# A change to a kernel

A Trainium2 kernel in raw Bass. Each change is traced through the code before it is run; then its result is given, and at the end why.

## The inputs

The reference program's inputs, by name, type and shape:

~~~text
x: float32 [625, 512]
src: int32 [10000]
dst: int32 [10000]
edge_type_3: int32 [10000]
edge_weight1: float32 [10000, 1]
node_type_3: int32 [625]
L0_gnn_W_rel: float32 [3, 512, 512]
L0_gnn_b_rel: float32 [3, 512]
L0_gnn_W_self: float32 [3, 512, 512]
L0_gnn_b_self: float32 [3, 512]
L1_gnn_W_l: float32 [3, 512, 512]
L1_gnn_W_r: float32 [3, 512, 512]
L1_gnn_b: float32 [3, 512]
L1_gnn_ln_g: float32 [3, 512]
L1_gnn_ln_b: float32 [3, 512]
L2_gnn_eps: float32 [4]
L2_gnn_We: float32 [4, 1, 512]
L2_gnn_be: float32 [4, 512]
L2_gnn_W1: float32 [4, 512, 512]
L2_gnn_b1: float32 [4, 512]
L2_gnn_gamma: float32 [4, 512]
L2_gnn_beta: float32 [4, 512]
L2_gnn_W2: float32 [4, 512, 512]
L2_gnn_b2: float32 [4, 512]
L3_gnn_W_l: float32 [512, 512]
L3_gnn_W_r: float32 [512, 512]
L3_gnn_b: float32 [512]
~~~

## The kernel

This version passes the check below. Parts that the changes do not touch are left out, as marked.

~~~python
from contextlib import ExitStack
import numpy as np
import concourse.bass as bass
from concourse import mybir
ALU = mybir.AluOpType
ACT = mybir.ActivationFunctionType
AX_X = mybir.AxisListType.X
F32 = mybir.dt.float32
BF16 = mybir.dt.bfloat16
F16 = mybir.dt.float16
F32R = mybir.dt.float32r
I32 = mybir.dt.int32
P = 128
N = 625
D = 512
E = 10000
NT = -(-N // P)
NP = NT * P
KT = D // P
EP = 125
EC = E // EP
R = N // NT
ND = R + 1
C2 = N + 1
HC = (312, 314)
NB = NT * NT
TE = (E + NT * (P - 1)) // P
TF = -(-(E - NB * (P - 1)) // P)
TL = TE - TF
SG = 10
# ... lines 31 to 36 left out
MR = 4
QR = 10
NREC = 4
PK = 5
NW = -(-TE // PK)
NREL = 3
NL1 = 3
NL2 = 4
ZR = 5
SR = 3
SK = 4
LAG = 3
EARLY = 10
HI, LO = 0, 1
THREE = ((HI, HI), (HI, LO), (LO, HI))
LN_EPS = 1e-5
RBANK = (5, 6, 0, 1, 2, 3, 4, 5, 6, 0, 1, 2, 3, 4, 5)
FIRST = (1, 2, 4, 6, 8)
SECOND = (3, 5, 7, 9, 10)
HJOBS = ((0, 0), (1, 0), (0, 1), (1, 1), (2, 0), (2, 1), (3, 0), (3, 1))
HBANKS = (0, 1, 2, 3, 4, 7, 5, 6)
# ... lines 58 to 60 left out
NROW = 22
# ... lines 62 to 64 left out
APAD = -(-NT * N // 8) * 8
# ... lines 66 to 69 left out
ORDER = [*range(LEAD)]
# ... lines 71 to 75 left out
SETS = (TL + 1) // 2
ADDS = TL // 2
# ... lines 78 to 82 left out
        self.eng, self.sem, self.n = eng, sem, 0
    def link(self, ins):
        self.n += 1
        ins.then_inc(self.sem, 1)
        self.eng.wait_ge(self.sem, self.n)
def build(nc, x, src, dst, etype, ew, ntype, weights, b_rel, b_self, b1_l1, ln_g, ln_b,
          eps, we, be, cols, b2, b3, out):
    rw_d = nc.dram_tensor("rows_split", (2, NROW, D), F32).ap()
    xr_d = nc.dram_tensor("rel_rows", (NREL * N, D), F32).ap()
# ... lines 92 to 97 stand in the diff
            return ctx.enter_context(nc.sbuf_tensor(name, shape, dt))
        def sem(name):
            return ctx.enter_context(nc.semaphore(name))
        def region(name, nbytes):
            ctx.enter_context(nc.sbuf_tensor(name, [P, nbytes // 4], F32))
            return nc.sbuf_base - nbytes
        def at(base, off, name, shape, dt=F32):
            return nc.alloc_sbuf_tensor_at(name, shape, dt, offset=base + off)
        B = sb("block_in", [P, NT, D])
        X = sb("x_cur", [P, NT, D])
        h_at = region("work_region", NT * D * 4)
        H = at(h_at, 0, "work", [P, NT, D])
        tr_sl = at(h_at, 0, "tr_sl", [TF, P])
        tr_w = at(h_at, 4 * P, "tr_w", [TF, 2, P], F32R)
        W = [sb(f"w{i}", [P, 2, KT, D], F32R) for i in range(2)]
        WS = sb("w_stage", [P, KT, D])
        z_at = region("z_region", ZR * 2 * D * 4)
        XT = at(z_at, 0, "xT", [P, 2, KT, C2], F32R)
        Z = at(z_at, 0, "z_parts", [P, ZR, 2, D], F32R)
        g_at = region("g_region", 2 * NT * D * 4)
        XS = at(g_at, 0, "x_parts", [P, 2, NT, D], F32R)
# ... lines 119 to 177 left out
        AT = at(a_at, 0, "adjT", [P, 2, APAD], F32R)[:, :, 0:NT * N].rearrange("p a (s n) -> p a s n", s=NT)
        SD = at(a_at, 0, "onehot_dst_b", [P, 2, CG, P], BF16)
        SDL = at(a_at, 4 * CG * P, "onehot_dst_rest", [P, 2, CL, P], BF16)
        assert 4 * P * (CG + CL) <= APAD * 4
        TC = at(a_at, APAD * 4, "counts", [P, NT, N])
        YB = at(a_at, 0, "rel_rows_out", [P, 2 * NT, D])
        l_at = region("l_region", 52224)
        L = at(l_at, 0, "gather_lhs", [P, TF, P], F32R)
# ... lines 186 to 189 left out
        SS = at(l_at, 0, "onehot_src_b", [P, 2, CG, P], BF16)
        SSL = at(l_at, 4 * CG * P, "onehot_src_rest", [P, 2, CL, NT * P], BF16)
        M = at(l_at, 0, "gathered_parts", [P, MR, 2, D], F32R)
        g_off = 4 * CG * P + 4 * CL * NT * P
        G = [at(l_at, g_off + 2048 * i, f"gathered{i}", [P, D]) for i in range(13)]
        G += [at(g_at, 2048 * i, f"gathered{13 + i}", [P, D]) for i in range(GR - 13)]
        assert MR * 4096 <= g_off and g_off + 2048 * 13 <= 52224 and TF * P * 4 + 2048 * (QR + 1) <= 52224
        OHL = at(l_at, 0, "slot_low", [EP, 2, SG, P], F32R)
        EQ = at(l_at, 10240, "slot_high", [EP, 2, SG, TE])
        RH = [at(l_at, 16896 + 13312 * i, f"slot_recs{i}", [EP, SG, NREC, TE], F32R) for i in range(2)]
        oh = at(l_at, 0, "oh", [EP, NB, EC])
        run = at(l_at, 8192, "run", [EP, NB, EC])
        ext = at(l_at, 16384, "picked", [EP, 2, NB, EC])
# ... lines 203 to 221 stand in the diff
        ident = sb("ident", [P, P])
# ... lines 223 to 229 stand in the diff
        zero = sb("zero", [P, P], BF16)
# ... lines 231 to 236 stand in the diff
        eps1 = sb("eps1", [P, NL2])
        colt = sb("colt", [P, 3, NL2, KT])
        st = sb("st", [P, 2 * NT, 2, 6])
        mv = sb("mv", [P, 2 * NT, 2])
        sd = sb("sd", [P, 2 * NT])
        rstd = sb("rstd", [P, 2 * NT])
        sc = sb("sc", [P, 2, KT])
        msc = sb("msc", [P, KT])
        HR = H[:, :, :].rearrange("p t d -> p (t d)")[:, 0:KT * C2].rearrange("p (k n) -> p k n", k=KT)
        ps = ctx.enter_context(nc.psum_tensor("ps", [P, 8, D], F32))
        psf = ps[:, :, :].rearrange("p a n -> p (a n)")
# ... lines 248 to 260 left out
        z_done = sem("z_done")
# ... lines 262 to 304 left out
        y_hi = sem("y_hi")
        y_out = sem("y_out")
        bself_in = sem("b_self_in")
        bias_in = [sem(f"bias{i}_in") for i in range(2)]
        row_in = sem("ln_rows_in")
        tr_done = sem("tr_done")
        tr_hi = sem("tr_hi")
# ... lines 312 to 320 stand in the diff
        x_made = sem("x_made")
        b_made = sem("b_made")
        sum_made = sem("sum_made")
        xs_hi = sem("xs_hi")
# ... lines 325 to 332 left out
        q_add = sem("queue_rows_added")
        web_in = sem("we_rows_in")
        beb_in = sem("be_rows_in")
        q_set = sem("queue_rows_set")
# ... lines 337 to 351 left out
        sg_out = sem("sg_out")
# ... lines 353 to 356 left out
        TR_L1 = [NT + NT * l for l in range(NL1)]
        TR_L2 = [NT + NT * NL1 + NT * l for l in range(NL2)]
        TR_L3 = NT + NT * NL1 + NT * NL2
        Y_L1 = [NT * l for l in range(NL1 + 1)]
        XM_L1 = [NT * l for l in range(NL1)]
        XM_L3 = NT * (NL1 + 1)
        WJ_L1 = [6, 8, 10, 20]
# ... lines 364 to 369 stand in the diff
            return ps[:, k, :].rearrange("p (b n) -> p b n", n=P)[:, 0:PIECES[k], 0:R]
        def columns(bank):
            return ps[:, bank, 0:KT * R].rearrange("p (k m) -> p k m", m=R)
        block = ctx.enter_context(nc.Block())
        def wpieces(j):
            return KT * (j + 1)
        @block.sync
        def _(sp):
            def w_load(j):
                if j:
# ... lines 380 to 386 stand in the diff
            def xs_row_load(l):
                for a in (HI, LO):
                    for q, row in ((R, WE + l), (R + 1, WE + l), (R + 2, BE + l)):
                        sp.dma_start(XS[q:q + 1, a, :, :].bitcast(F32),
                                     rw_d[a:a + 1, row:row + 1, :].broadcast_to([1, NT, D])).then_inc(xs_rows, 16)
            def web_load(l):
                sp.dma_start(WEB[:, :], we[l:l + 1, :].broadcast_to([P, D])).then_inc(web_in, 16)
            def beb_load(l):
                sp.dma_start(BEB[:, :], be[l:l + 1, :].broadcast_to([P, D])).then_inc(beb_in, 16)
            def node_rows(l):
                for n in range(NT):
                    sp.wait_ge(xb_made, NT * l + n + 1)
                    for lo, hi in ROWS:
                        sp.dma_start(xb_d[n * R + lo:n * R + hi, :], H[lo:hi, n, :]).then_inc(xb_out, 16)
# ... lines 401 to 409 left out
            sp.dma_start(eps1[:, :], eps.broadcast_to([P, NL2])).then_inc(small_in, 16)
            sp.dma_start(colt[:, :, :, :], cols).then_inc(small_in, 16)
            sp.wait_ge(rows_split, 1)
            sp.dma_start(rw_d[HI, :, :], RWH.bitcast(F32)).then_inc(rows_out, 16)
            sp.dma_start(rw_d[LO, :, :], RWL.bitcast(F32)).then_inc(rows_out, 16)
            sp.wait_ge(rows_out, 32)
            sp.dma_start(BREL[:, :, :].bitcast(F32), rw_d[:, B_REL:B_REL + NREL, :]).then_inc(brel_in, 16)
# ... lines 417 to 447 left out
            sp.wait_ge(m_free, TE)
            for c in range(LCH):
                sp.dma_start(L0[:, c, :], sl_d[:, c * LW:(c + 1) * LW].broadcast_to([P, LW])).then_inc(l_raw, 16)
            w_load(9)
# ... lines 452 to 458 stand in the diff
            ln_load(2)
            bias_load(3, B2)
            w_load(12)
# ... lines 462 to 467 stand in the diff
                sp.wait_ge(s_out[i], 16 * (NG // SR))
            def s_load(l, g):
                if g >= SR:
                    sp.wait_ge(z_free, l * TE + SK * (g - SR + 1))
# ... lines 472 to 479 left out
            for l in range(NL2):
                if l == 0:
                    sp.wait_ge(o_done, NT * NL1)
# ... lines 483 to 491 left out
                if l < NL2 - 1:
                    for g in range(SR):
                        s_load(l + 1, g)
                    sp.wait_ge(q_set, SETS * (l + 1))
                    sp.wait_ge(q_add, ADDS * (l + 1))
                    web_load(l + 1)
# ... lines 498 to 503 stand in the diff
                sp.dma_start(out[n * R:(n + 1) * R, :], H[0:R, n, :]).then_inc(o_out, 16)
            sp.wait_ge(o_out, 16 * NT)
        @block.gpsimd
        def _(gp):
# ... lines 508 to 510 left out
            gp.memset(ident[:, :], 0.0).then_inc(tri0, 1)
            gp.memset(pone[:, :], 1.0).then_inc(tri0, 1)
            gp.memset(ones[:, :], 1.0).then_inc(consts, 1)
            gp.memset(onef[:, :], 1.0).then_inc(consts, 1)
# ... lines 515 to 531 left out
            def w_low(j, k):
                gp.wait_ge(w_hi, KT * j + k + 1)
                gp.tensor_tensor(W[j % 2][:, LO, k, :], WS[:, k, :], W[j % 2][:, HI, k, :].bitcast(F32),
                                 ALU.subtract).then_inc(w_split, 1)
# ... lines 536 to 561 left out
            def queue_rows(l, k):
                row = bass.IndirectOffsetOnAxis(ap=srci[:, k:k + 1], axis=0)
# ... lines 564 to 571 left out
            for l in range(NL2):
                gp.wait_ge(beb_in, 16 * (l + 1))
                for n in range(NT):
# ... lines 575 to 578 left out
                    gp.tensor_tensor(H[0:R, n, :], X[0:R, n, :], BEB[0:R, :], ALU.add).then_inc(xb_made, 1)
# ... lines 580 to 585 left out
        def _(pe):
            def transposes(bank, rows):
                for k in range(KT):
                    mm = pe.transpose(ps[:, bank, k * R:(k + 1) * R], rows[:, k * P:(k + 1) * P], ident[0:R, 0:R])
                mm.then_inc(tr_done, 1)
            def natural(bank, lt, w, n, first=True, last=True, fresh=None):
                for k in range(KT):
                    if fresh is not None:
                        pe.wait_ge(w_split, wpieces(fresh - 1) + k + 1)
                    for a, b in THREE:
                        mm = pe.matmul(ps[0:R, bank, :], lt[:, a, k, n * R:(n + 1) * R], w[:, b, k, :],
                                       start=first and k == 0 and (a, b) == THREE[0],
                                       stop=last and k == KT - 1 and (a, b) == THREE[-1])
                return mm
# ... lines 600 to 602 left out
            def word(which, i):
                reg = words[i % 2]
                pe.reg_load(reg, packed[0:1, which, i:i + 1])
                return pe.snap(reg)
            def field(w, shift, mask, top):
                return nc.s_assert_within(pe.snap((w >> shift) & mask), 0, top,
                                          skip_runtime_bounds_check_because="packed on the chip from bucket numbers")
            def rest_word(i):
                pe.reg_load(rest_reg, packed[0:1, 1, i:i + 1])
                return pe.snap(rest_reg)
# ... lines 613 to 619 stand in the diff
            pe.matmul(ps[:, 7, NB:2 * NB], ones[:, :], run[:, :, EC - 1], start=True, stop=True).then_inc(pre_made, 1)
            pe.wait_ge(x_in, 16 * len(ROWS))
            for n in range(NT):
                transposes(n, B[0:R, n, :])
            def rel_tile(r, n):
                q = NT * r + n
                bank = RBANK[q]
# ... lines 627 to 633 left out
                pe.matmul(ps[0:R, bank, :], one2[:, 0:R], BREL[:, r, :], start=False, stop=True).then_inc(y_done, 1)
            def slot_group(g):
                pe.wait_ge(so_val, g + 1)
                pe.wait_ge(so_w, g + 1)
                for c in range(SG):
                    mm = pe.matmul(ps[:, 7, 0:NREC * TE], OHL[:, g % 2, c, :],
                                   RH[g % 2][:, c, :, :].rearrange("p a t -> p (a t)"),
                                   start=g == 0 and c == 0, stop=g == NSG - 1 and c == SG - 1)
                mm.then_inc(so_used, 1)
            for n in range(NT):
                rel_tile(0, n)
            for g in range(NSG):
                rel_tile(1 + g // NT, g % NT)
                slot_group(g)
                if g == 4:
# ... lines 649 to 651 left out
                    pe.transpose(ps[0:1, 6, P:2 * P], bt[:, 1:2], ident[:, :]).then_inc(bt_tr, 1)
# ... lines 653 to 656 left out
            for n in range(NT):
                mm = pe.transpose(ps[0:NREL, 4, n * R:(n + 1) * R] if n < 4 else ps[0:NREL, 3, 0:R],
# ... lines 659 to 669 left out
            for g in range(NCF):
                pe.wait_ge(cnt_made, g + 1)
                for k in range(CG):
                    t = g * CG + k
                    if t % PK == 0:
                        wd = word(0, t // PK)
                    b = field(wd, 6 * (t % PK), 31, NB - 1)
                    mm = pe.matmul(psf[:, bass.ds(b * P, P)], SS[:, g % 2, k, :], SD[:, g % 2, k, :],
                                   start=False, stop=False, skip_group_check=True)
                mm.then_inc(c_used, 1)
            for t in range(TF, TE):
# ... lines 681 to 683 left out
                if t == TF or t % PK == 0:
                    wd = word(1, t // PK)
                d = field(wd, 6 * (t % PK), 7, NT - 1)
                for b in range(NT):
                    mm = pe.matmul(psf[:, bass.ds(d * P + b * NT * P, P)], SSL[:, g % 2, k, b * P:(b + 1) * P],
# ... lines 689 to 691 left out
            for b in range(7):
                mm = zeros(b, False)
            mm.then_inc(c_done, 1)
            def fill(j):
# ... lines 696 to 702 left out
                for a, b in THREE:
                    mm = pe.matmul(ps[0:R, 5 + i % 3, :], XT[:, a, k, n * R:(n + 1) * R], W[(NREL + t) % 2][:, b, k, :],
                                   start=k == 0 and (a, b) == THREE[0], stop=k == KT - 1 and (a, b) == THREE[-1])
                if k == KT - 1:
                    mm.then_inc(self_done, 1)
# ... lines 708 to 713 left out
            for i, t in enumerate(ORDER):
                if t < TF:
                    if t % PK == 0:
                        wd = word(1, t // PK)
# ... lines 718 to 725 left out
                for a in (HI, LO):
                    mm = pe.matmul(ps[0:R, d, :], S[:, i // SK % SR, i % SK, :], M[:, i % MR, a, :],
                                   start=False, stop=False, skip_group_check=True)
                mm.then_inc(m_free, 1)
# ... lines 730 to 733 left out
            pe.wait_ge(bself_in, 16)
            for n in range(NT):
                for a in (HI, LO):
                    mm = pe.matmul(ps[0:R, n, :], TYP[:, n * R:(n + 1) * R], BSELF[:, a, :],
# ... lines 738 to 778 stand in the diff
                x_tile(l, 3)
                y_tile(l, 1)
                x_tile(l, 4)
                y_tile(l, 2)
                y_tile(l, 3)
# ... lines 784 to 789 stand in the diff
                        x_tile(l + 1, n - 2)
            for n in range(3):
                x_tile(0, n)
            for l in range(NL1):
                mean_layer(l, l < NL1 - 1)
            pe.wait_ge(l_rows, 16 * LCH)
            pe.wait_ge(l_set, LCH)
            for l in range(NL2):
                pe.wait_ge(xs_made, NT * (l + 1))
                pe.wait_ge(xs_rows, 96 * (l + 1))
                for i in range(TE + LAG):
                    t = ORDER[i] if i < TE else TE
                    if t < TF:
                        if t % PK == 0:
                            old, wd = wd if t else None, word(1, t // PK)
# ... lines 805 to 807 left out
                        for a in (HI, LO):
                            mm = pe.matmul(ps[:, 5 + t % 3, :], L[:, t, :], XS[:, a, bass.ds(s, 1), :],
                                           start=a == HI, stop=a == LO)
                        mm.then_inc(gat_done, 1)
# ... lines 812 to 816 left out
                    if i >= LAG:
# ... lines 818 to 824 left out
                        else:
                            last = max(t for t in ORDER[:min(i, TE - 1) + 1] if t < TF)
# ... lines 827 to 830 left out
                        for a in (HI, LO):
                            mm = pe.matmul(ps[0:R, d, :], S[:, j // SK % SR, j % SK, :], Z[:, g % ZR, a, :],
                                           start=False, stop=False, skip_group_check=True)
                        mm.then_inc(z_free, 1)
# ... lines 835 to 840 left out
                for i, (o, h) in enumerate(HJOBS):
# ... lines 842 to 845 left out
                    for k in range(KT):
                        for a, b in THREE:
                            mm = pe.matmul(ps[:, HBANKS[i], 0:HC[h]], W[0][:, a, k, o * P:(o + 1) * P],
                                           GT[:, b, k, HC[0] * h:HC[0] * h + HC[h]],
                                           start=k == 0 and (a, b) == THREE[0],
# ... lines 851 to 857 stand in the diff
                for group in KGROUPS:
                    for n in range(NT):
                        for k in group:
                            if n == 0:
                                pe.wait_ge(ht_out, l * KT + k + 1)
                            for a, b in THREE:
                                mm = pe.matmul(ps[0:R, n, :], XT[:, a, k, n * R:(n + 1) * R], W[1][:, b, k, :],
                                               start=False, stop=k == KT - 1 and (a, b) == THREE[-1])
                        if k == KT - 1:
                            mm.then_inc(w2_done, 1)
# ... lines 868 to 871 left out
        def _(act):
            def tr_high(bank, to, n, count):
                act.wait_ge(tr_done, count)
                nc.scalar.copy(to[:, HI, :, n * R:(n + 1) * R], columns(bank)).then_inc(tr_hi, 1)
            def w_high(j, k):
                act.wait_ge(ws_in, 16 * (j + 1))
                nc.scalar.copy(W[j % 2][:, HI, k, :], WS[:, k, :]).then_inc(w_hi, 1)
# ... lines 879 to 887 stand in the diff
                nc.scalar.activation(to, rows, ACT.Identity, bias=nmr[0:R, n:n + 1], scale=rstd[0:R, n:n + 1])\
# ... lines 889 to 895 stand in the diff
                tr_high(n, XT, n, n + 1)
            act.wait_ge(rows_in, 16 * 7)
            nc.scalar.copy(RWH, RW).then_inc(rows_hi, 1)
            w_highs(0)
            def rel_copy(r, n):
                q = NT * r + n
                act.wait_ge(y_done, q + 1)
                to = YB[0:R, q, :] if r < 2 else X[0:R, n, :]
                nc.scalar.copy(to, ps[0:R, RBANK[q], :]).then_inc(yb_out, 1)
            def slot_weights(g):
                act.wait_ge(so_made, g + 1)
                for a in ((HI, LO) if g % 2 else (LO,)):
                    for c in range(SG):
                        ins = nc.scalar.activation(RH[g % 2][:, c, 2 + a, :], EQ[:, g % 2, c, :], ACT.Copy,
                                                   scale=wparts[:, a, g * SG + c:g * SG + c + 1].bitcast(F32))
# ... lines 911 to 926 left out
            nc.scalar.copy(TYP[:, 4 * R:N], ps[0:NREL, 3, 0:R]).then_inc(typ_out, 1)
            act.wait_ge(rec_tr, 1)
            nc.scalar.copy(tr_sl[:, :], ps[0:TF, 7, 0:P])
            nc.scalar.copy(tr_w[:, HI, :], ps[0:TF, 7, P:2 * P]).then_inc(rec_rows, 1)
# ... lines 931 to 933 left out
            for k in range(4):
                nc.scalar.copy(TCB[:, 4 * k:4 * k + PIECES[k], :], counted(k)).then_inc(c_out, 1)
            for t in range(TE):
# ... lines 937 to 939 left out
                nc.scalar.copy(M[:, t % MR, HI, :], G[t % GR][:, :]).then_inc(m_hi, 1)
# ... lines 941 to 953 left out
                if t in range(W6_AT, W6_AT + 8, 2):
                    w_high(6, (t - W6_AT) // 2)
            for n in range(NT + 1):
                if n < NT:
# ... lines 958 to 963 stand in the diff
            w_highs(7)
            def queue_set(l, k):
                if k == 0:
                    act.wait_ge(web_in, 16 * (l + 1))
                if k >= QR:
                    act.wait_ge(z_made, l * TE + STEP[TF + k - QR] + 1)
                nc.scalar.activation(Q[k % QR][:, :], WEB[:, :], ACT.Copy, scale=wt[:, TF + k:TF + k + 1])\
                    .then_inc(q_set, 1)
            def mean_parts(l):
                y_high(5, 0, Y_L1[l] + 1)
                tr_high(3, XT, 3, TR_MEAN[l] + 4)
                y_high(6, 1, Y_L1[l] + 2)
                tr_high(4, XT, 4, TR_MEAN[l] + 5)
                y_high(7, 2, Y_L1[l] + 3)
                y_high(5, 3, Y_L1[l] + 4)
                y_high(6, 4, Y_L1[l] + 5)
            for l in range(NL1):
# ... lines 981 to 1007 stand in the diff
                    normal(H[0:R, n, :], ps[0:R, n, :], n, NT * NL1 + FIRST[n], h_made)
                if 1 <= n <= NT:
                    root(NT + n - 1, NT * NL1 + SECOND[n - 1])
            act.wait_ge(x_made, NT * (NL1 + 1))
            act.wait_ge(o_done, NT * NL1)
            for n in range(NT):
                nc.scalar.copy(XS[0:R, HI, n, :], X[0:R, n, :]).then_inc(xs_hi, 1)
            for n in range(NT):
                nc.scalar.copy(B[0:R, n, :], X[0:R, n, :]).then_inc(b_made, 1)
            for l in range(NL2):
                k = EARLY
                for i, t in enumerate(ORDER):
# ... lines 1020 to 1023 left out
                    else:
# ... lines 1025 to 1027 left out
                        else:
                            act.wait_ge(q_add, ADDS * l + (t - TF) // 2 + 1)
# ... lines 1030 to 1032 left out
                    nc.scalar.activation(Z[:, g % ZR, HI, :], of, ACT.Relu).then_inc(z_hi, 1)
# ... lines 1034 to 1046 left out
                def h_high(o):
                    act.wait_ge(ht_norm, l * KT + o + 1)
                    nc.scalar.activation(XT[:, HI, o, :], HR[:, o, :], ACT.Relu).then_inc(ht_hi, 1)
                for i, (o, h) in enumerate(HJOBS):
                    act.wait_ge(ht_done, 8 * l + i + 1)
                    nc.scalar.activation(HR[:, o, HC[0] * h:HC[0] * h + HC[h]], ps[:, HBANKS[i], 0:HC[h]],
                                         ACT.Identity, bias=colt[:, 0, l, o:o + 1]).then_inc(ht_raw, 1)
# ... lines 1054 to 1059 left out
                if l < NL2 - 1:
                    for n in range(NT + 1):
                        if n < NT:
                            act.wait_ge(w2_done, NT * l + n + 1)
                            nc.scalar.activation(XS[0:R, HI, n, :], ps[0:R, n, :], ACT.Relu).then_inc(xs_hi, 1)
                        if n:
                            act.wait_ge(xs_made, NT * (l + 1) + n)
                            nc.scalar.activation(X[0:R, n - 1, :], ps[0:R, n - 1, :], ACT.Relu).then_inc(x_kept, 1)
            act.wait_ge(ht_done, 8 * NL2)
            w_highs(20)
            act.wait_ge(w2_done, NT * NL2)
# ... lines 1071 to 1076 stand in the diff
            mean_parts(NL1)
            act.wait_ge(x_made, XM_L3 + NT)
            for n in range(NT):
                nc.scalar.copy(B[0:R, n, :], X[0:R, n, :]).then_inc(b_made, 1)
# ... lines 1081 to 1087 stand in the diff
        def _(v):
            chain = Chain(v, dve)
            link = chain.link
            v.memset(zero[:, :], 0.0).then_inc(dve_step, 1)
            v.memset(epst[:, :], LN_EPS).then_inc(dve_step, 1)
            v.memset(one2[:, :].bitcast(F32), 1.0).then_inc(dve_step, 1)
# ... lines 1094 to 1118 left out
            def tr_low(bank, to, n, count):
                v.wait_ge(tr_hi, count)
# ... lines 1121 to 1318 left out
            for t in range(TE):
# ... lines 1320 to 1330 left out
                v.tensor_tensor(M[:, t % MR, LO, :], G[t % GR][:, :], M[:, t % MR, HI, :].bitcast(F32),
                                ALU.subtract).then_inc(m_made, 1)
# ... lines 1333 to 1341 left out
            def stats(rows, n):
                link(v.bn_stats(st[0:R, n, 0, :], rows))
                v.bn_aggr(mv[0:R, n, :], st[0:R, n, 0, :]).then_inc(ln_var, 1)
            def normed(to, rows, n, count):
                v.wait_ge(ln_sd, count)
                link(v.reciprocal(rstd[0:R, n:n + 1], sd[0:R, n:n + 1]))
# ... lines 1348 to 1355 stand in the diff
                v.scalar_tensor_tensor(out=nmr[0:R, n:n + 1], in0=mv[0:R, n, 0:1], scalar=-1.0, in1=rstd[0:R, n:n + 1],
                                       op0=ALU.mult, op1=ALU.mult).then_inc(ln_ready, 1)
            v.wait_ge(self_out, 3 * NT)
            for n in range(NT + 1):
                if n < NT:
                    v.wait_ge(agg_done, n + 1)
                    link(v.tensor_tensor(H[0:R, n, :], ps[0:R, n, :], H[0:R, n, :], ALU.add))
                    link(v.scalar_tensor_tensor(out=H[0:R, n, :], in0=H[0:R, n, :], scalar=0.0, in1=B[0:R, n, :],
                                                op0=ALU.max, op1=ALU.add))
# ... lines 1365 to 1376 stand in the diff
                y_low(6, 1, Y_L1[l] + 2)
                tr_low(4, XT, 4, TR_MEAN[l] + 5)
                y_low(7, 2, Y_L1[l] + 3)
# ... lines 1380 to 1392 stand in the diff
            def affine_mult(l, n):
                v.wait_ge(h_made, NT * l + n + 1)
                link(v.tensor_tensor(H[0:R, n, :], H[0:R, n, :], ROW[0:R, 0, :], ALU.mult))
            for l in range(NL1 - 1):
                mean_parts(l)
# ... lines 1398 to 1403 left out
                for n in range(NT + 1):
# ... lines 1405 to 1411 left out
                    if n:
                        link(v.tensor_tensor(H[0:R, n - 1, :], H[0:R, n - 1, :], ROW[0:R, 1, :], ALU.add))
                        v.scalar_tensor_tensor(out=X[0:R, n - 1, :], in0=H[0:R, n - 1, :], scalar=0.0,
                                               in1=X[0:R, n - 1, :], op0=ALU.max, op1=ALU.add).then_inc(x_made, 1)
# ... lines 1416 to 1421 left out
            v.wait_ge(row_in, 32 * NL1)
# ... lines 1423 to 1448 left out
            for l in range(NL2):
# ... lines 1450 to 1487 left out
                def h_low(o):
                    v.wait_ge(ht_hi, l * KT + o + 1)
                    v.scalar_tensor_tensor(out=XT[:, LO, o, :], in0=HR[:, o, :], scalar=0.0,
                                           in1=XT[:, HI, o, :].bitcast(F32), op0=ALU.max,
                                           op1=ALU.subtract).then_inc(ht_out, 1)
                for o in range(KT):
# ... lines 1494 to 1497 left out
                    v.bn_aggr(mv[:, o, :], st[:, o, :, :].rearrange("p a s -> p (a s)")).then_inc(bn_var, 1)
# ... lines 1499 to 1502 left out
                for n in range(NT):
                    if l < NL2 - 1:
                        v.wait_ge(xs_hi, NT * (l + 1) + n + 1)
                        v.scalar_tensor_tensor(out=XS[0:R, LO, n, :], in0=ps[0:R, n, :], scalar=0.0,
                                               in1=XS[0:R, HI, n, :].bitcast(F32), op0=ALU.max,
                                               op1=ALU.subtract).then_inc(xs_made, 1)
                    else:
                        v.wait_ge(w2_done, NT * l + n + 1)
                        v.wait_ge(b_made, 2 * NT)
                        link(v.scalar_tensor_tensor(out=H[0:R, n, :], in0=ps[0:R, n, :], scalar=0.0, in1=B[0:R, n, :],
                                                    op0=ALU.max, op1=ALU.add))
                        stats(H[0:R, n, :], n)
                        scale(n, NT * (NL1 + 2) + n + 1)
            for n in range(3):
                tr_low(n, XT, n, TR_L3 + n + 1)
            mean_parts(NL1)
# ... lines 1519 to 1525 stand in the diff
                v.wait_ge(ln_sd, NT * (NL1 + 3) + n + 1)
                link(v.reciprocal(rstd[0:R, n:n + 1], sd[0:R, n:n + 1]))
                v.tensor_scalar(H[0:R, n, :], H[0:R, n, :], mv[0:R, n, 0:1], rstd[0:R, n:n + 1], ALU.subtract,
                                ALU.mult).then_inc(o_made, 1)
# ... lines 1530 to 1558 left out
~~~

## The check

Each version is built for the chip and then run in the instruction-level simulator with its race detector on. The run must end, and the outputs must be finite and agree with the reference within bounds. A version can fail by a data race, a semaphore race, a deadlock, NaN or inf, wrong values, a read of memory that it has not written, or a refusal by the build. The simulator fills memory that was never written with NaN and refuses most reads of bytes that still belong to an earlier tile.

## Change 1, to the kernel above

~~~diff
--- before.py
+++ after.py
@@ -92,6 +92,7 @@
     sl_d = nc.dram_tensor("edge_src_rows", (1, TF * P), F32).ap()
     wl_d = nc.dram_tensor("edge_w_rows", (2, TF * P), F32).ap()
     s_d = nc.dram_tensor("onehot_rows", (P, TE, R), F32).ap()
+    dg_d = nc.dram_tensor("deg_row_parts", (4, N), F32).ap()
     xb_d = nc.dram_tensor("node_rows", (N, D), F32).ap()
     with ExitStack() as ctx:
         def sb(name, shape, dt=F32):
@@ -203,19 +204,28 @@
         S = sb("onehot_dst", [P, SR, SK, R], F32R)
         BREL = at(g_at, 14336, "b_rel_parts", [2, NREL, D], F32R)
         BSELF = at(g_at, 14336, "b_self_parts", [NREL, 2, D], F32R)
-        BIAS = sb("bias_parts", [2, 2, D], F32R)
+        BIAS = sb("bias_parts", [4, 2, D], F32R)
         r_at = region("row_region", 2 * D * 4)
         ROW = at(r_at, 0, "ln_rows", [P, 2, D])
         TYP = at(r_at, 0, "type_onehot", [NREL, N], F32R)
         RW = ROW[0:NROW, 0, :]
         RWH = H[0:NROW, 0, :].bitcast(F32R)
         RWL = H[0:NROW, 1, :].bitcast(F32R)
-        slf = sb("slf", [P, TE])
-        rowi = sb("rowi", [P, TE], I32)
+        rec_at = region("record_region", 1376)
+        slf = at(rec_at, 0, "slf", [P, TE])
+        rowi = at(rec_at, 352, "rowi", [P, TE], I32)
+        dlf = at(rec_at, 704, "dlf", [P, TE])
+        sgf = at(rec_at, 1056, "sgf", [P, TL])
+        srcf = at(rec_at, 1184, "srcf", [P, TL])
+        CLO = at(rec_at, 0, "count_low_blocks", [P, 2, R], F32R)
+        bm = at(rec_at, 1024, "block_max", [P, NB])
+        bmx = at(rec_at, 1152, "block_max_column", [NB, 1])
+        score = at(rec_at, 1184, "block_score", [1, NB])
+        tops = at(rec_at, 1312, "top_blocks", [1, 3, 2])
+        topsi = at(rec_at, 1344, "top_blocks_i", [1, 3, 2], I32)
+        best, bestf, srcbf = tops[:, 0, :], tops[:, 1, :], tops[:, 2, :]
+        besti, srcb, cword = topsi[:, 0, :], topsi[:, 1, :], topsi[:, 2, :]
         srci = sb("srci", [P, TL], I32)
-        srcf = sb("srcf", [P, TL])
-        sgf = sb("sgf", [P, TL])
-        dlf = sb("dlf", [P, TE])
         dlo = sb("dlo", [P, TE])
         wt = sb("wt", [P, TE])
         packed = sb("packed", [1, 2, NW], I32)
@@ -223,7 +233,7 @@
         iota1 = sb("iota1", [P, P + 1])
         iotar = iota1[:, 1:P + 1]
         d_at = region("degree_region", 2560)
-        rdeg = at(d_at, 0, "rdeg", [P, N])
+        DGR = at(d_at, 0, "deg_rows", [4, N], F32R)
         WEB = at(d_at, 0, "we_rows", [P, D])
         iota5 = at(d_at, 0, "iota5", [P, NT * P], F16)
         nmr = sb("nmr", [P, 2 * NT])
@@ -231,6 +241,11 @@
         one2 = sb("one2", [2, ND], F32R)
         onef = sb("onef", [P, P])
         epst = sb("epst", [P, 1])
+        degp = sb("deg", [P, NT])
+        rdegp = sb("rdeg", [P, NT])
+        epsd = sb("eps_deg2", [P, NT])
+        DG4 = at(l_at, TF * P * 4, "deg_four", [P, NT, 4])
+        DGH = at(l_at, TF * P * 4 + 512, "deg_high", [4, N], F32R)
         pidx = sb("pidx", [P, 1])
         pone = sb("pone", [P, 1])
         maskc = sb("type_columns", [P, NT, NREL])
@@ -312,9 +327,23 @@
         tr_out = sem("tr_out")
         deg_done = sem("deg_done")
         deg_made = sem("deg_made")
-        an_made = sem("an_made")
         at_hi = sem("at_hi")
         at_made = sem("at_made")
+        xd_made = sem("xd_made")
+        dgr_tr = sem("dgr_tr")
+        dgr_hi = sem("dgr_hi")
+        dgr_lo = sem("dgr_lo")
+        dgr_made = sem("dgr_made")
+        dgr_out = sem("dgr_out")
+        zb_done = sem("zb_done")
+        dgr_in = sem("dgr_in")
+        bm_made = sem("bm_made")
+        bm_tr = sem("bm_tr")
+        bmx_made = sem("bmx_made")
+        bmx_tr = sem("bmx_tr")
+        cword_made = sem("cword_made")
+        clo_done = sem("clo_done")
+        clo_made = sem("clo_made")
         o_done = sem("o_done")
         ln_var = sem("ln_var")
         ln_sd = sem("ln_sd")
@@ -364,6 +393,8 @@
         WJ_L2 = [12 + 2 * l for l in range(NL2)]
         TR_MEAN = [*TR_L1, TR_L3]
         XM_MEAN = [*XM_L1, XM_L3]
+        TCK = TC[:, :, :].rearrange("p s (d n) -> p (s d) n", n=R)
+        ATL = AT[:, LO, :, :].rearrange("p s n -> p (s n)").bitcast(F32)
         TCB = TC[:, :, :].rearrange("p s (d n) -> p (s d) n", n=R)
         PIECES = [min(4, NB - 4 * k) for k in range(7)]
         def counted(k):
@@ -380,7 +411,8 @@
                     sp.wait_ge(w_split, wpieces(j - 1))
                 sp.dma_start(WS[:, :, :], weights[WSRC[j]].rearrange("(k p) n -> p k n", p=P)).then_inc(ws_in, 16)
             def bias_load(k, row):
-                sp.dma_start(BIAS[:, k % 2, :].bitcast(F32), rw_d[:, row, :]).then_inc(bias_in[k % 2], 16)
+                for i in (0, 2):
+                    sp.dma_start(BIAS[i:i + 2, k % 2, :].bitcast(F32), rw_d[:, row, :]).then_inc(bias_in[k % 2], 16)
             def ln_load(l):
                 for i, r in ((0, ln_g), (1, ln_b)):
                     sp.dma_start(ROW[:, i, :], r[l:l + 1, :].broadcast_to([P, D])).then_inc(row_in, 16)
@@ -452,7 +484,6 @@
             sp.wait_ge(x_made, XM_L1[1] + NT)
             ln_load(1)
             bias_load(2, B1 + 2)
-            web_load(0)
             w_load(10)
             w_load(11)
             sp.wait_ge(x_made, XM_L1[2] + NT)
@@ -462,6 +493,11 @@
             for c in range(LCH):
                 sp.wait_ge(l_set, c + 1)
                 sp.dma_start(L0[R:R + 2, c, :], wl_d[:, c * LW:(c + 1) * LW]).then_inc(l_rows, 16)
+            sp.wait_ge(dgr_made, 1)
+            sp.dma_start(dg_d, DGR[:, :].bitcast(F32)).then_inc(dgr_out, 16)
+            sp.wait_ge(zb_done, NL1)
+            sp.wait_ge(dgr_out, 16)
+            web_load(0)
             w_load(13)
             sp.wait_ge(m_free, TE)
             for i in range(SR):
@@ -498,6 +534,9 @@
                     sp.wait_ge(ht_done, 8 * (l + 1))
                     xs_row_load(l + 1)
                     node_rows(l + 1)
+            sp.wait_ge(q_set, SETS * NL2)
+            sp.wait_ge(q_add, ADDS * NL2)
+            sp.dma_start(DGR[:, :].bitcast(F32), dg_d).then_inc(dgr_in, 16)
             w_load(21)
             for n in range(NT):
                 sp.wait_ge(o_made, n + 1)
@@ -613,7 +652,7 @@
             words = [pe.alloc_register(f"tile_word{i}") for i in range(2)]
             rest_reg = pe.alloc_register("rest_word")
             def bias(bank, k):
-                return pe.matmul(ps[0:R, bank, :], one2[:, 0:R], BIAS[:, k % 2, :], start=True, stop=False)
+                return pe.matmul(ps[0:R, bank, :], one2[:, 0:R], BIAS[0:2, k % 2, :], start=True, stop=False)
             pe.wait_ge(consts, 10)
             pe.wait_ge(tot_made, 1)
             pe.matmul(ps[:, 7, 0:NB], tri[:, :], run[:, :, EC - 1], start=True, stop=True)
@@ -738,41 +777,80 @@
                                    start=False, stop=a == LO)
                 mm.then_inc(agg_done, 1)
             pe.wait_ge(self_out, NREL * NT)
-            for h in range(2):
+            for n in range(NT):
                 for s in range(NT):
-                    mm = pe.matmul(ps[:, 6 + h, 0:313 - h], onef[0:R, :], TC[0:R, s, 313 * h:313 + 312 * h],
+                    mm = pe.matmul(ps[0:R, 7, n:n + 1], TC[0:R, s, n * R:(n + 1) * R], onef[0:R, 0:1],
                                    start=s == 0, stop=s == NT - 1)
             mm.then_inc(deg_done, 1)
             def x_tile(l, n):
-                pe.wait_ge(x_made, XM_MEAN[l] + n + 1)
-                transposes(n, X[0:R, n, :])
+                pe.wait_ge(xd_made, NT * l + n + 1)
+                transposes(n, H[0:R, n, :])
             def y_tile(l, n):
                 if n == 0:
                     pe.wait_ge(w_split, wpieces(WJ_L1[l]))
                 pe.wait_ge(tr_out, TR_MEAN[l] + n + 1)
-                if l == 0 and n in (1, 2):
+                if l == 0 and n == 2:
                     pe.wait_ge(deg_made, 1)
                 if n >= 3:
                     pe.wait_ge(y_out, Y_L1[l] + n - 2)
                 natural(5 + n % 3, XT, W[0], n).then_inc(y_done, 1)
             def z_tile(l, n):
-                k = l if l < NL1 else NL1 + NL2
                 if n == 0:
                     pe.wait_ge(w_split, wpieces(WJ_L1[l] + 1))
-                    pe.wait_ge(bias_in[k % 2], 16 * (k // 2 + 1))
-                bias(n, k)
-                mm = natural(n, XT, W[1], n, first=False, last=False)
+                mm = natural(n, XT, W[1], n, last=False)
                 if n == NT - 1:
                     mm.then_inc(z_done, 1)
+            def z_bias(l):
+                k = l if l < NL1 else NL1 + NL2
+                pe.wait_ge(bias_in[k % 2], 32 * (k // 2 + 1))
+                if l == NL1:
+                    pe.wait_ge(dgr_in, 16)
+                else:
+                    pe.wait_ge(dgr_made, 1)
+                for n in range(NT):
+                    mm = pe.matmul(ps[0:R, n, :], DGR[:, n * R:(n + 1) * R], BIAS[:, k % 2, :],
+                                   start=False, stop=False)
+                mm.then_inc(zb_done, 1)
+            def deg_rows():
+                pe.wait_ge(y_out, 4)
+                for n in range(NT):
+                    mm = pe.transpose(ps[0:4, 7, n * R:(n + 1) * R] if n < 4 else ps[0:4, 5, 0:R],
+                                      DG4[0:R, n, :], ident[0:R, 0:R])
+                mm.then_inc(dgr_tr, 1)
+            def block_max():
+                pe.wait_ge(y_out, NT)
+                pe.wait_ge(bm_made, 1)
+                pe.transpose(ps[0:NB, 6, 0:R], bm[0:R, :], ident[0:R, 0:R]).then_inc(bm_tr, 1)
+            def block_row():
+                pe.wait_ge(bmx_made, 1)
+                pe.transpose(ps[0:1, 6, P:P + NB], bmx[:, :], ident[0:NB, 0:NB]).then_inc(bmx_tr, 1)
+            def low_blocks():
+                pe.wait_ge(cword_made, 1)
+                pe.wait_ge(at_made, NT)
+                for j in range(2):
+                    wd = low_word(j)
+                    b = field(wd, 6, 31, NB - 1)
+                    mm = pe.matmul(ps[0:R, 5, P * (j + 1):P * (j + 1) + R], ident[0:R, 0:R],
+                                   ATL[0:R, bass.ds(b * R, R)], start=True, stop=True)
+                mm.then_inc(clo_done, 1)
+            def low_word(j):
+                pe.reg_load(words[j], cword[0:1, j:j + 1])
+                return pe.snap(words[j])
+            def mean_low(l):
+                if l == 0:
+                    pe.wait_ge(clo_made, 1)
+                pe.wait_ge(y_out, Y_L1[l] + NT)
+                for j in range(2):
+                    wd = low_word(j)
+                    s = field(wd, 0, 7, NT - 1)
+                    d = field(wd, 3, 7, NT - 1)
+                    pe.matmul(psf[0:R, bass.ds(d * D, D)], CLO[0:R, j, :], XS[0:R, HI, bass.ds(s, 1), :],
+                              start=False, stop=False, skip_group_check=True)
             def mean_tile(l, n):
-                if n == 0:
-                    pe.wait_ge(y_out, Y_L1[l] + NT)
-                    if l == 0:
-                        pe.wait_ge(at_made, NT)
                 for s in range(NT):
-                    for a, b in THREE:
-                        mm = pe.matmul(ps[0:R, n, :], AT[0:R, a, s, n * R:(n + 1) * R], XS[0:R, b, s, :],
-                                       start=False, stop=s == NT - 1 and (a, b) == THREE[-1])
+                    for b in (HI, LO):
+                        mm = pe.matmul(ps[0:R, n, :], AT[0:R, HI, s, n * R:(n + 1) * R], XS[0:R, b, s, :],
+                                       start=False, stop=s == NT - 1 and b == LO)
                 mm.then_inc(o_done, 1)
             def mean_layer(l, follow):
                 y_tile(l, 0)
@@ -784,6 +862,12 @@
                 y_tile(l, 4)
                 for n in range(NT):
                     z_tile(l, n)
+                    if l == 0 and n < NT - 1:
+                        (lambda: None, deg_rows, block_max, block_row)[n]()
+                    if l == 0 and n == NT - 2:
+                        low_blocks()
+                z_bias(l)
+                mean_low(l)
                 for n in range(NT):
                     mean_tile(l, n)
                     if follow and n >= 2:
@@ -851,7 +935,7 @@
                                            stop=k == KT - 1 and (a, b) == THREE[-1])
                     mm.then_inc(ht_done, 1)
                 pe.wait_ge(w_split, wpieces(WJ_L2[l] + 1))
-                pe.wait_ge(bias_in[(NL1 + l) % 2], 16 * ((NL1 + l) // 2 + 1))
+                pe.wait_ge(bias_in[(NL1 + l) % 2], 32 * ((NL1 + l) // 2 + 1))
                 for n in range(NT):
                     pe.wait_ge(ht_raw, 8 * l + n + 1)
                     bias(n, NL1 + l)
@@ -879,9 +963,10 @@
             def w_highs(j):
                 for k in range(KT):
                     w_high(j, k)
-            def root(n, count):
+            def root(n, count, eps=None):
                 act.wait_ge(ln_var, count)
-                nc.scalar.activation(sd[0:R, n:n + 1], mv[0:R, n, 1:2], ACT.Sqrt, bias=epst[0:R, 0:1])\
+                nc.scalar.activation(sd[0:R, n:n + 1], mv[0:R, n, 1:2], ACT.Sqrt,
+                                     bias=epst[0:R, 0:1] if eps is None else eps[0:R, n:n + 1])\
                     .then_inc(ln_sd, 1)
             def normal(to, rows, n, count, made):
                 act.wait_ge(ln_ready, count)
@@ -889,7 +974,12 @@
                     .then_inc(made, 1)
             def y_high(bank, n, count):
                 act.wait_ge(y_done, NREL * NT + count)
-                nc.scalar.copy(XS[0:R, HI, n, :], ps[0:R, bank, :]).then_inc(y_hi, 1)
+                nc.scalar.activation(XS[0:R, HI, n, :], ps[0:R, bank, :], ACT.Copy, scale=rdegp[0:R, n:n + 1])\
+                    .then_inc(y_hi, 1)
+            def by_degree(n, count):
+                act.wait_ge(x_made, count)
+                nc.scalar.activation(H[0:R, n, :], X[0:R, n, :], ACT.Copy, scale=degp[0:R, n:n + 1])\
+                    .then_inc(xd_made, 1)
             act.wait_ge(edges_in, 64)
             nc.scalar.copy(wparts[:, HI, :], e_w[:, :]).then_inc(wp_hi, 1)
             for n in range(NT):
@@ -958,6 +1048,8 @@
                     root(n, n + 1)
                 if n:
                     normal(X[0:R, n - 1, :], H[0:R, n - 1, :], n - 1, n, x_made)
+                    act.wait_ge(deg_made, 1)
+                    by_degree(n - 1, n)
                 if 2 <= n < NT:
                     tr_high(n - 2, XT, n - 2, TR_L1[0] + n - 1)
             act.wait_ge(self_done, 3 * NT)
@@ -981,27 +1073,36 @@
                 mean_parts(l)
                 if l == 0:
                     for s in range(NT):
-                        act.wait_ge(an_made, s + 1)
                         nc.scalar.copy(AT[:, HI, s, :], TC[:, s, :]).then_inc(at_hi, 1)
+                    act.wait_ge(dgr_tr, 1)
+                    nc.scalar.copy(DGH[:, 0:4 * R], ps[0:4, 7, 0:4 * R])
+                    nc.scalar.copy(DGH[:, 4 * R:N], ps[0:4, 5, 0:R]).then_inc(dgr_hi, 1)
                     act.wait_ge(x_made, NT)
                     for n in range(NT):
                         nc.scalar.copy(B[0:R, n, :], X[0:R, n, :]).then_inc(b_made, 1)
+                    act.wait_ge(dgr_lo, 1)
+                    nc.scalar.copy(DGR[0:2, :], DGH[0:2, :].bitcast(F32)).then_inc(dgr_made, 1)
+                    act.wait_ge(clo_done, 1)
+                    nc.scalar.copy(CLO[0:R, :, :], ps[0:R, 5, P:3 * P].rearrange("p (j n) -> p j n", n=P)[:, :, 0:R])\
+                        .then_inc(clo_made, 1)
                 w_highs(8 + 2 * l)
+                act.wait_ge(z_done, l + 1)
+                w_highs(9 + 2 * l)
                 if l == NL1 - 1:
                     for k in range(0, EARLY, 2):
                         queue_set(0, k)
-                act.wait_ge(z_done, l + 1)
-                w_highs(9 + 2 * l)
                 if l < NL1 - 1:
-                    for n in range(NT + 1):
+                    for n in range(NT + 2):
                         if n < NT:
-                            root(n, NT * (l + 1) + n + 1)
+                            root(n, NT * (l + 1) + n + 1, epsd)
                             normal(H[0:R, n, :], ps[0:R, n, :], n, NT * (l + 1) + n + 1, h_made)
-                        if n >= 3:
+                        if n >= 2:
+                            by_degree(n - 2, XM_L1[l + 1] + n - 1)
+                        if 3 <= n <= NT:
                             tr_high(n - 3, XT, n - 3, TR_L1[l + 1] + n - 2)
             for n in range(NT + 2):
                 if n < NT:
-                    root(n, NT * NL1 + FIRST[n])
+                    root(n, NT * NL1 + FIRST[n], epsd)
                 if n >= 2:
                     normal(X[0:R, n - 2, :], H[0:R, n - 2, :], NT + n - 2, NT * NL1 + SECOND[n - 2], x_made)
                 if n < NT:
@@ -1071,6 +1172,7 @@
             for n in range(NT):
                 root(n, NT * (NL1 + 2) + n + 1)
                 normal(X[0:R, n, :], H[0:R, n, :], n, NT * (NL1 + 2) + n + 1, x_made)
+                by_degree(n, XM_L3 + n + 1)
                 if n >= 2:
                     tr_high(n - 2, XT, n - 2, TR_L3 + n - 1)
             w_highs(21)
@@ -1081,7 +1183,8 @@
             act.wait_ge(b_made, 3 * NT)
             for n in range(NT):
                 act.wait_ge(o_done, NT * NL1 + n + 1)
-                nc.scalar.activation(X[0:R, n, :], ps[0:R, n, :], ACT.Sigmoid).then_inc(sg_out, 1)
+                nc.scalar.activation(X[0:R, n, :], ps[0:R, n, :], ACT.Sigmoid, scale=rdegp[0:R, n:n + 1])\
+                    .then_inc(sg_out, 1)
             for n in range(NT):
                 root(n, NT * (NL1 + 3) + n + 1)
         @block.vector
@@ -1348,8 +1451,9 @@
                 return v.tensor_scalar(to, rows, mv[0:R, n, 0:1], rstd[0:R, n:n + 1], ALU.subtract, ALU.mult)
             def y_low(bank, n, count):
                 v.wait_ge(y_hi, count)
-                v.tensor_tensor(XS[0:R, LO, n, :], ps[0:R, bank, :], XS[0:R, HI, n, :].bitcast(F32),
-                                ALU.subtract).then_inc(y_out, 1)
+                v.scalar_tensor_tensor(out=XS[0:R, LO, n, :], in0=ps[0:R, bank, :], scalar=rdegp[0:R, n:n + 1],
+                                       in1=XS[0:R, HI, n, :].bitcast(F32), op0=ALU.mult,
+                                       op1=ALU.subtract).then_inc(y_out, 1)
             def scale(n, count):
                 v.wait_ge(ln_sd, count)
                 link(v.reciprocal(rstd[0:R, n:n + 1], sd[0:R, n:n + 1]))
@@ -1365,12 +1469,16 @@
                     stats(H[0:R, n, :], n)
                 if n:
                     scale(n - 1, n)
+                if n == 1:
+                    v.wait_ge(deg_done, 1)
+                    link(v.tensor_scalar(degp[0:R, :], ps[0:R, 7, 0:NT], 1.0, None, ALU.max))
+                    v.reciprocal(rdegp[0:R, :], degp[0:R, :])
+                    v.scalar_tensor_tensor(out=epsd[0:R, :], in0=degp[0:R, :], scalar=LN_EPS, in1=degp[0:R, :],
+                                           op0=ALU.mult, op1=ALU.mult)
+                    v.tensor_copy(DG4[0:R, :, :], degp[0:R, :].unsqueeze(2).broadcast_to([R, NT, 4]))\
+                        .then_inc(deg_made, 1)
                 if 2 <= n < NT:
                     tr_low(n - 2, XT, n - 2, TR_L1[0] + n - 1)
-            v.wait_ge(deg_done, 1)
-            v.tensor_scalar(rdeg[:, 0:313], ps[:, 6, 0:313], 1.0, None, ALU.max)
-            link(v.tensor_scalar(rdeg[:, 313:N], ps[:, 7, 0:312], 1.0, None, ALU.max))
-            v.reciprocal(rdeg[:, :], rdeg[:, :]).then_inc(deg_made, 1)
             def mean_parts(l):
                 y_low(5, 0, Y_L1[l] + 1)
                 tr_low(3, XT, 3, TR_MEAN[l] + 4)
@@ -1380,13 +1488,35 @@
                 y_low(5, 3, Y_L1[l] + 4)
                 y_low(6, 4, Y_L1[l] + 5)
                 if l == 0:
-                    v.wait_ge(deg_made, 1)
-                    for s in range(NT):
-                        v.tensor_tensor(TC[:, s, :], TC[:, s, :], rdeg[:, :], ALU.mult).then_inc(an_made, 1)
+                    link(v.tensor_reduce(bm[0:R, :], TCK[0:R, :, :], AX_X, ALU.max))
+                    v.sem_inc(bm_made, 1)
                     for s in range(NT):
                         v.wait_ge(at_hi, s + 1)
                         v.tensor_tensor(AT[:, LO, s, :], TC[:, s, :], AT[:, HI, s, :].bitcast(F32),
                                         ALU.subtract).then_inc(at_made, 1)
+                        if s == 1:
+                            v.wait_ge(bm_tr, 1)
+                            v.tensor_reduce(bmx[:, :], ps[0:NB, 6, 0:R], AX_X, ALU.max).then_inc(bmx_made, 1)
+                    v.wait_ge(dgr_hi, 1)
+                    v.tensor_tensor(DGR[:, 0:4 * R], ps[0:4, 7, 0:4 * R], DGH[:, 0:4 * R].bitcast(F32), ALU.subtract)
+                    v.tensor_tensor(DGR[:, 4 * R:N], ps[0:4, 5, 0:R], DGH[:, 4 * R:N].bitcast(F32), ALU.subtract)\
+                        .then_inc(dgr_lo, 1)
+                    v.wait_ge(bmx_tr, 1)
+                    link(v.tensor_scalar(score[:, :], ps[0:1, 6, P:P + NB], 4096.0, 32.0, ALU.is_gt, ALU.mult))
+                    link(v.tensor_tensor(score[:, :], score[:, :], iota1[0:1, 0:NB], ALU.add))
+                    link(v.tensor_reduce(best[:, 0:1], score[:, :], AX_X, ALU.max))
+                    link(v.scalar_tensor_tensor(out=score[:, :], in0=score[:, :], scalar=best[:, 0:1], in1=score[:, :],
+                                                op0=ALU.is_lt, op1=ALU.mult))
+                    link(v.tensor_reduce(best[:, 1:2], score[:, :], AX_X, ALU.max))
+                    link(v.tensor_copy(besti, best))
+                    link(v.tensor_scalar(besti, besti, 31, None, ALU.bitwise_and))
+                    link(v.tensor_copy(bestf, besti))
+                    link(v.tensor_scalar(srcb, bestf, 13.0, None, ALU.mult))
+                    link(v.tensor_scalar(srcb, srcb, 6, None, ALU.logical_shift_right))
+                    link(v.tensor_copy(srcbf, srcb))
+                    link(v.tensor_scalar(bestf, bestf, 72.0, None, ALU.mult))
+                    v.scalar_tensor_tensor(out=cword, in0=srcbf, scalar=-39.0, in1=bestf,
+                                           op0=ALU.mult, op1=ALU.add).then_inc(cword_made, 1)
             def set_lhs(c):
                 v.tensor_scalar(L1[:, c, :], L0[:, c, :], pidx[:, 0:1], pone[:, 0:1], ALU.is_equal,
                                 ALU.max).then_inc(l_set, 1)
@@ -1519,7 +1649,8 @@
             v.wait_ge(b_made, 3 * NT)
             for n in range(NT):
                 v.wait_ge(sg_out, n + 1)
-                link(v.tensor_tensor(H[0:R, n, :], ps[0:R, n, :], X[0:R, n, :], ALU.mult))
+                link(v.scalar_tensor_tensor(out=H[0:R, n, :], in0=ps[0:R, n, :], scalar=rdegp[0:R, n:n + 1],
+                                            in1=X[0:R, n, :], op0=ALU.mult, op1=ALU.mult))
                 link(v.tensor_tensor(H[0:R, n, :], H[0:R, n, :], B[0:R, n, :], ALU.add))
                 stats(H[0:R, n, :], n)
             for n in range(NT):
~~~

### Trace

1. The hunks, in order.
   - DRAM `dg_d` (4, 625) is added.
   - `BIAS` grows to 4 partitions. The record tensors move into a 1376-byte region shared with `CLO`, `bm`, `bmx`, `score`, `tops`, `topsi`.
   - `DGR` replaces `rdeg`. `degp`, `rdegp`, `epsd` are added, and `DG4`/`DGH` go in `l_region`.
   - `an_made` goes and about fifteen semaphores come.
   - SP: bias loads double, `web_load(0)` moves later, and `dg_d` is stored and reloaded.
   - PE: degree columns in bank 7, `x_tile` from H, `z_bias`, `deg_rows`, `block_max`, `block_row`, `low_blocks`, `mean_low`, and a shorter `mean_tile`.
   - ACT: `by_degree`, scaled `y_high`, `epsd` roots, a scaled sigmoid.
   - DVE: degree work, scaled `y_low`, block choice, the scaled final product.

2. Record overlays. TE = 10635//128 = 83, TF = 54, TL = 29. `slf` is 0..332, `rowi` 352..684, `dlf` 704..1036, `sgf` 1056..1172, `srcf` 1184..1300. Later `CLO` is 0..1000, `bm` 1024..1124, `bmx` 1152..1156, `score` 1184..1284, `tops` 1312..1336, `topsi` 1344..1368. All lie inside 1376 and the later names are mutually disjoint. The first overwrite (`bm`) comes after degree and layer-0 y work. The record readers are in omitted lines; `srci`, `dlo` and `wt`, which outlive that phase, keep their own tensors. Nothing printed reads an old name later.

3. `DG4` is at 27648..27728 and `DGH` at 28160..30660 of `l_region`. Are old gather buffers still read there? DVE writes `DG4` after `deg_done`, which PE raises after every aggregate matmul, hence after ACT and DVE consumed G. `L` ends at 54*512 = 27648. The queue and any row tile above it sit in omitted lines; the printed `queue_set(0, k)` runs in layer 2, long after `DGH`. No printed overlap in time.

4. Degrees. For n=0..4 and s=0..4, PE writes `ps[0:R, 7, n:n + 1]`. Each start clears the bank's bits and not its data, as the Trainium skill's PSUM page states, so finished columns survive. The bank was evacuated, by `self_out` 15. DVE at n==1 waits `deg_done`, links `degp`, then writes `rdegp`, `epsd`, `DG4`, with `deg_made` on the last. Could DVE wait forever? PE needs only `self_out`, which DVE itself waited before the loop. ACT at n=1 passes root(1) and normal(0), both supplied before or at DVE n=1. No cycle. `y_tile(0, 2)` reuses bank 7 after `deg_made`; dropping n=1 is right because bank 6 holds no degree.

5. `xd_made` counts: 5 in the first loop, 5 in each of two follow loops, so 15, then L3. PE waits 5l+n+1, with l=3 giving 16..20. In a follow loop ACT at n does `by_degree(n-2)` waiting base+n-1; n=2 asks for one x_made, n=6 for five. H[n-2] was last read by DVE before that increment. PE's `x_tile(l+1, n-2)` follows `mean_tile(l, n)`, which supplies ACT's root(n), so at n=4 ACT can reach `by_degree(2)`. `tr_high(n-3)` runs at 3..5, sources made one trip earlier. ACT's next write to H[n] follows `o_done`, hence PE's transposes.

6. Algebra. XT holds deg·X; y is multiplied by the source rdeg, so y is the unscaled product. Root plus deg·bias plus counts·y equals deg times the old sum. LN with deg²·eps gives the old LN. The final stage multiplies by `rdegp` in both the sigmoid and the product. The values agree.

7. `DGR` rows. DVE writes the low part on rows 0..3 and raises `dgr_lo`; ACT then overwrites rows 0:2 with high and raises `dgr_made`. BIAS rows 0,1 and 2,3 are both hi, lo, so K=4 gives all four products. L2's `bias` keeps rows 0:2. Bias waits: k=2 needs 64 after loads 0 and 2, k=3 needs 64 after 1 and 3, k=7 needs 128. Slot 1's reload follows layer-2 x_made, past `z_bias(1)`; slot 0's third load follows layer-1 x_made, past `z_bias(0)`.

8. `z_bias` uses start=False after `natural(..., last=False)` with its first start, so it accumulates. WEB shares bytes with `DGR`: `web_load(0)` waits `zb_done` 3 and `dgr_out` 16. The reload waits `q_set` and `q_add` totals for all four layers, the same pair that guards each WEB reload. `z_bias(NL1)` waits `dgr_in`.

9. Does moving `web_load(0)` close a cycle? SP then issues `w_load(13)`. PE reaches `zb_done` 3 using weights 10 and 11, already loaded. ACT does `w_highs(12)`, waits `z_done` 3, does `w_highs(13)`, then the queue. PE needs none of those for `z_bias(2)`. It drains.

10. Layer-0 banks. `deg_rows` waits y_out 4, so bank 7 (n=2) and bank 5 (n=0, 3) are read out. `block_max` waits y_out 5 before bank 6. `block_row` writes bank 6 after `bmx_made`. `low_blocks` writes bank 5 columns 128.. and 256.. after `cword_made`, which follows DVE's reads and, through `dgr_hi`, ACT's. `mean_low` waits `clo_made` before PE goes on to bank 5 again.

11. Cycle check there. PE order is z0, z1, deg_rows, z2, block_max, z3, block_row, low_blocks, z4. DVE: `bm_made`, AT low pieces, `bm_tr` at s=1, `dgr_hi`, `dgr_lo`, `bmx_tr`, `cword`. ACT: five AT copies, `dgr_tr`, `dgr_made`, `clo_done`. Every wait is fed by an earlier item of another queue; ACT reaches `dgr_hi` without `cword`. Fine.

12. Is `ACT` copying AT HI without `an_made` safe? TC is no longer rewritten before the copy, since DVE's write of AT's low half over the same bytes waits `at_hi`, and `deg_made` was waited earlier by ACT, ordering DVE's prior work. AT's older tenants were consumed before aggregation.

13. Cword: block b=5s+d, word = 64b+8d+s = 72b-39s. The source is 13b>>6: b=4 gives 0, 5 gives 1, 14 gives 2, 15 gives 3, 24 gives 4. At most two cells can exceed 4096 with 10000 edges. Without a heavy block the scores pick 24 and 23, adding zero low parts. This needs `iota1` to start at 0; its fill is omitted, yet `iotar` being its slice from 1 suits slots where empty is 0. Dropping low counts elsewhere needs F32R to be exact up to 4096; the Trainium skill does not say. Omitting CLO times XS low is a second-order term.

14. Operands: `CLO`, `XS` and `DGR` matmuls are F32R on both sides, `ATL` with `ident` F32 on both. No GpSimd access to PSUM is added, and each new DVE instruction reads at most one PSUM tensor. Links separate the scalar chain, and `v.sem_inc` follows a completed link. Space grows by roughly 200 bytes, so no sum is formed.

15. Weighing: no printed line leaves an unordered access, a cycle or a wrong factor. The riskiest new access is WEB over `DGR`, closed by `sp.wait_ge(zb_done, NL1)` with `dgr_out`. The remaining doubt is the omitted fills and layouts (`iota1`, the l_region queue) and the F32R width. The forecast is a pass.

Verdict before the run: it passes the check (chance of passing: 79 in 100).

### Result

The version passed the check.

## Why change 1 passed

A near version failed with a data race:

~~~text
RaceCondition: Single-core race (core 0)
WRITE(we_rows_165) without proper synchronization with prior op READ(deg_rows_164) which is PE instruction #1453, but this WRITE is only synchronized with PE instructions through #1448. The current op is SDMA packets on HWDGE queue of SP (qSPDynamicHW) engines 0,1,2,3,4,5,6,7,8,9,10,11,12,13,14,15 (#102 on engine 0).
Prior Instruction I-5752 :  PE Matmult out=[dt.float32@ps_set+2048:[[4096, 125], [1, 512]]] in=[dt.float32r@bias_parts_set:[[1024, 4], [1, 512]], dt.float32r@deg_rows_164_set+500:[[625, 4], [1, 125]]] start_tensor_calc=False stop_tensor_calc=False tile_size=(32, 128) tile_position=(0, 0) 
[cut]
~~~

From that version to this one:

~~~diff
--- before.py
+++ after.py
@@ -336,4 +336,5 @@
         dgr_made = sem("dgr_made")
         dgr_out = sem("dgr_out")
+        zb_done = sem("zb_done")
         dgr_in = sem("dgr_in")
         bm_made = sem("bm_made")
@@ -495,5 +496,5 @@
             sp.wait_ge(dgr_made, 1)
             sp.dma_start(dg_d, DGR[:, :].bitcast(F32)).then_inc(dgr_out, 16)
-            sp.wait_ge(z_done, NL1)
+            sp.wait_ge(zb_done, NL1)
             sp.wait_ge(dgr_out, 16)
             web_load(0)
@@ -808,5 +809,7 @@
                     pe.wait_ge(dgr_made, 1)
                 for n in range(NT):
-                    pe.matmul(ps[0:R, n, :], DGR[:, n * R:(n + 1) * R], BIAS[:, k % 2, :], start=False, stop=False)
+                    mm = pe.matmul(ps[0:R, n, :], DGR[:, n * R:(n + 1) * R], BIAS[:, k % 2, :],
+                                   start=False, stop=False)
+                mm.then_inc(zb_done, 1)
             def deg_rows():
                 pe.wait_ge(y_out, 4)
~~~

The tightest place is the reuse of the degree bytes. `DGR` and `WEB` both start at offset 0 of `d_at`. In layer 2 PE reads `DGR` in five `z_bias` matmuls, and SP then overwrites those bytes with `web_load(0)`. The line that holds is `sp.wait_ge(zb_done, NL1)`, fed by `mm.then_inc(zb_done, 1)` on the last matmul of each `z_bias`. Three calls give the required 3. PE matmuls complete in program order (Trainium skill, TensorE page), so the last one covers the other four. `dgr_out` separately covers the DMA that reads `DGR`.

The near version waited for `z_done`, which `z_tile` raises on the last `natural` matmul, before `z_bias`. Its message says the `we_rows_165` write is ordered only through PE #1448, while #1453 reads `deg_rows_164`. That read has offset 500 = 4·125 and output offset 2048 = 4·512, so it is n=4. The gap of five equals the five bias matmuls; #1448 is likely the matmul that raises `z_done`. The n=4 slice starts at byte 2000 and WEB ends at 2048, so the two really overlap. The deciding rule comes from the code and the message: a DMA that overwrites bytes PE reads must wait for a signal that covers the last of those reads.

The trace in hindsight. The forecast was right. Steps 8 and 9 decided it: they name `zb_done` 3 and `dgr_out` 16 as the guards on WEB over `DGR`, and show that the later load closes no cycle. Step 15 ranks this access as the riskiest, and the near version's message confirms that.

Step 7 is false where it says "slot 0's third load follows layer-1 x_made": the load there is `bias_load(2, B1 + 2)`, slot 0's second after k=0. Its ordering conclusion stands.

Steps 2, 3, 12 and 13 leaned partly on left-out lines: record readers, `l_region` tenants, earlier users of AT, and the `iota1` fill. The pass settles these for the tested inputs only. F32R exactness up to 4096 on a chip is not run.

To carry over. When a buffer's last reader moves behind an existing completion signal and another tensor reuses its bytes, check that the overwriting DMA waits on an increment that covers that new last reader, such as one attached to it, and that the count covers every call up to it.
